# A change to a kernel

A Trainium2 kernel in raw Bass. Each change is traced through the code before it is run; then its result is given, and at the end why.

## The inputs

From the reference program:

~~~python
kernel_name = 'mk_vit_tower_postln_d1_tok_img1024_r4_00a1e9'
~~~

The reference program's inputs, by name, type and shape:

~~~text
x: float32 [8, 3, 256, 256]
L0_tok_scharr: float32 [2, 1, 3, 3]
L0_attn_A_log: float32 [64]
L0_attn_D: float32 [256]
L0_attn_C_re: float32 [256, 64]
L0_attn_C_im: float32 [256, 64]
L0_attn_log_dt: float32 [256]
L0_ffn_Wr1: float32 [256, 64]
L0_ffn_br1: float32 [64]
L0_ffn_Wr2: float32 [64, 8]
L0_ffn_br2: float32 [8]
L0_ffn_Ws1: float32 [256, 1024]
L0_ffn_bs1: float32 [1024]
L0_ffn_Ws2: float32 [1024, 256]
L0_ffn_bs2: float32 [256]
L0_ffn_We1: float32 [8, 256, 1024]
L0_ffn_be1: float32 [8, 1024]
L0_ffn_We2: float32 [8, 1024, 256]
L0_ffn_be2: float32 [8, 256]
~~~

## The kernel

This version passes the check below. Parts that the changes do not touch are left out, as marked.

~~~python
from contextlib import ExitStack
import concourse.bass as bass
import numpy as np
from concourse import mybir
F32 = mybir.dt.float32
F32R = mybir.dt.float32r
I32 = mybir.dt.int32
U32 = mybir.dt.uint32
ALU = mybir.AluOpType
ACT = mybir.ActivationFunctionType
X = mybir.AxisListType.X
P = 128
B, COLORS, L, M = 8, 3, 256, 256
LH = L // P
TILES = B * LH
PAIRS = B // 2
W2 = 2 * M
N_STATE = 64
MP = M // 2
Q = 32
NB = L // Q
GRAY = (0.2989, 0.587, 0.114)
EPS = 1e-5
TOKENS = B * L
E, K_TOP = 8, 2
I, IC = 1024, 8
PAIRS1 = IC // 2
R1 = M // 4
T = 256
SHARED = TOKENS // T
SLOTS = K_TOP * TOKENS // T + E - 1
SLOTS += SLOTS % 2
GR = 8
SMALL = 9 * P + E * E
ZPARTS = 12
SOFT, SOFT2 = 4, 21
def shape_constants():
    pos, freq = np.arange(P)[:, None], np.arange(P)[None, :]
    def waves(n, k):
        ang = np.pi * (n * (2 * k + 1) % (4 * P)) / (2 * P)
        return [np.cos(ang), -np.sin(ang)]
    behind = [w * (pos > 0) for w in waves(pos - P, freq)]
    inverse = [w / P for w in waves(freq, pos)]
    dft = np.stack(waves(pos, freq) + behind + inverse, 1)
    row, col = pos, freq
    bands = [(row - col == dy - 1) for dy in range(3)]
    ramp = np.broadcast_to(col, (P, P))
    seam = np.zeros((P, 2, P))
    seam[0:3, 0, P - 1] = 1
    seam[3:6, 1, 0] = 1
    upto = np.broadcast_to((np.arange(E)[None, :] <= np.arange(E)[:, None]).reshape(1, -1), (P, E * E))
    small = np.concatenate([np.stack(bands + [row == col, row < col, np.ones((P, P)), ramp], 1).reshape(P, -1),
                            seam.reshape(P, -1), upto], 1)
    return np.ascontiguousarray(dft.reshape(P, -1), np.float32), np.ascontiguousarray(small, np.float32)
def front(nc, A, keep):
    hln, xT, scratch = keep["hln"], keep["xT"], keep["scratch"]
    small, eps_t, bank, wr1, br1 = keep["small"], keep["eps"], keep["bank"], keep["wr1"], keep["br1"]
    BAND = [small[:, i * P:(i + 1) * P] for i in range(3)]
    IDENT = small[:, 3 * P:4 * P]
    RAMP = small[:, 6 * P:7 * P]
    SEAM = [small[0:6, (7 + i) * P:(8 + i) * P] for i in range(2)]
    with ExitStack() as ctx:
        def sb(name, shape, dt=F32):
            return ctx.enter_context(nc.sbuf_tensor(name, shape, dt))
        def sem(name):
            return ctx.enter_context(nc.semaphore(name))
        NX = 3
# ... lines 68 to 82 left out
        far = sb("far", [P, MP, NB])
        c_in = sb("c_in", [P, 2, N_STATE])
        d_row = sb("d_row", [1, M])
        zero = sb("zero", [P, SLOTS * T * M // P // ZPARTS])
        taps_k = sb("taps_k", [P, LH, M])
        kf = sb("kf", [P, 2, 3, M])
        prod = sb("prod", [P, 3, 2, 2, W2])
        spec = sb("spec", [P, 3, 2, W2])
        stats = sb("stats", [P, TILES, 6])
        mv = sb("mv", [P, TILES, 2])
        sd = sb("sd", [P, TILES])
        rstd = sb("rstd", [P, TILES])
# ... lines 95 to 104 left out
        s_rows = [sem(f"s_rows{i}") for i in range(PAIRS)]
# ... lines 106 to 114 left out
        s_y = sem("s_y")
        s_stat, s_mv, s_sd, s_rstd = sem("s_stat"), sem("s_mv"), sem("s_sd"), sem("s_rstd")
        s_ln = sem("s_ln")
        s_xt, s_xtc = sem("s_xt"), sem("s_xtc")
        s_r1 = sem("s_r1")
        s_early = keep["s_early"]
        EDGE = [bank[0], bank[1]]
        YB = [bank[2], bank[3]]
        KFB = YB
        SPECTRA = keep["psum"][:, 4:8, :]
        KSUM = [bank[4 + i] for i in range(4)]
# ... lines 126 to 162 left out
        def _(pool):
            pool.memset(gray[:, :, :, 0:1], 0.0).then_inc(s_pad, 1)
            pool.memset(gray[:, :, :, M + 1:M + 2], 0.0).then_inc(s_pad, 1)
            pool.memset(c_decay, 0.0).then_inc(s_cz, 1)
            pool.memset(eps_t[:], EPS).then_inc(s_pad, 1)
            pool.memset(zero[:], 0.0).then_inc(s_pad, 1)
            def sum_filters(n):
                g, lh = n // 2, n % 2
                pool.wait_ge(s_abs, 2 * n + 2)
                pool.tensor_tensor(h[:, lh, g, :], half_abs[:, lh, 0, :], half_abs[:, lh, 1, :],
                                   ALU.add).then_inc(s_h, 1)
            def sum_products(g):
                for k in range(3):
                    pool.wait_ge(s_prod, 6 * g + 2 * k + 2)
                    if g and k == 0:
                        pool.wait_ge(s_y, LH * g)
                    pool.tensor_tensor(spec[:, k, 0, :], prod[:, k, 0, 0, :], prod[:, k, 0, 1, :],
                                       ALU.subtract).then_inc(s_diff, 1)
                    pool.tensor_tensor(spec[:, k, 1, :], prod[:, k, 1, 0, :], prod[:, k, 1, 1, :],
                                       ALU.add).then_inc(s_diff, 1)
                pool.wait_ge(s_diff, 6 * g + 6)
                pool.tensor_tensor(spec[:, 2], spec[:, 1], spec[:, 2], ALU.add).then_inc(s_spec, 1)
            sum_filters(0)
            sum_filters(1)
            sum_filters(2)
            sum_filters(3)
            for g in range(PAIRS):
                sum_products(g)
                if g + 2 < PAIRS:
                    sum_filters(2 * g + 4)
                    sum_filters(2 * g + 5)
# ... lines 194 to 212 left out
            def gray_first(b):
                act.wait_ge(s_image[b % NX], 16 * (b // NX + 1))
                act.activation(gray[:, :, b, 1:M + 1], image[:, b % NX, 0], ACT.Copy,
                               scale=GRAY[0]).then_inc(s_gray1, 1)
# ... lines 217 to 326 left out
            def transposes(g):
                pe.wait_ge(s_ln, g + 1)
                for c in range(2):
                    for t in range(4):
                        mm = pe.transpose(YB[c][:, t * P:(t + 1) * P], hln[:, 4 * g + t, c * P:(c + 1) * P], IDENT)
                    mm.then_inc(s_xt, 1)
# ... lines 333 to 477 left out
def experts(nc, A, keep, out):
    hln, xT, small, eps_t, bank = (keep[k] for k in ("hln", "xT", "small", "eps", "bank"))
# ... lines 480 to 482 left out
    BEFORE, ONES, RAMP = small[:, 4 * P:5 * P], small[:, 5 * P:6 * P], small[:, 6 * P:7 * P]
    IDENT = small[:, 3 * P:4 * P]
    UPTO = small[:, 9 * P:9 * P + E * E].rearrange("p (e f) -> p e f", f=E)
    with ExitStack() as ctx:
        def sb(name, shape, dt=F32):
            return ctx.enter_context(nc.sbuf_tensor(name, shape, dt))
        def sem(name):
            return ctx.enter_context(nc.semaphore(name))
# ... lines 491 to 493 left out
        w2_hi, w2_lo = sb("w2_hi", [P, 2, IC, M], F32R), sb("w2_lo", [P, 2, IC, M], F32R)
        x_hi, x_lo = sb("x_hi", [P, 2, 2, T], F32R), sb("x_lo", [P, 2, 2, T], F32R)
        h1 = keep["scratch"][:].rearrange("p (a t) -> p a t", t=T)
        rows = keep["scratch"][:].rearrange("p (n m) -> p n m", m=M)
        h1_hi, h1_lo = sb("h1_hi", [P, 2, IC, T], F32R), sb("h1_lo", [P, 2, IC, T], F32R)
        xs = sb("xs", [P, 2, 2, M])
        acc = sb("acc", [P, TILES, M])
        y = sb("y", [P, 2, 2, M])
        def rt(name, shape=(P, TILES, E), dt=F32):
            return sb(name, list(shape), dt)
        logit, eq, key, rank = rt("logit"), rt("eq"), rt("key"), rt("rank")
        pick = [rt("pick0"), rt("pick1")]
        best = [rt("best0", (P, TILES)), rt("best1", (P, TILES))]
        both = rt("both")
        col, col2 = rt("col", (P, TILES)), rt("col2", (P, TILES))
        gate_w = rt("gate_w", (P, 2, TILES))
# ... lines 510 to 515 left out
        stats, mv = sb("stats2", [P, TILES, 6]), sb("mv2", [P, TILES, 2])
        sd, rstd = sb("sd2", [P, TILES]), sb("rstd2", [P, TILES])
        s_logit = sem("s_logit")
        s_b1t, s_b1c = sem("s_b1t"), sem("s_b1c")
        s_soft = sem("s_soft")
        s_ro = sem("s_ro")
        s_picked = sem("s_picked")
        s_rank = sem("s_rank")
        s_pos = sem("s_pos")
        s_acc0 = sem("s_acc0")
        s_scat = sem("s_scat")
        s_w1h, s_w1l, s_w2h, s_w2l = sem("s_w1h"), sem("s_w1l"), sem("s_w2h"), sem("s_w2l")
        s_xs = [sem("s_xs0"), sem("s_xs1")]
        s_xt, s_xh, s_xl = sem("s_xt2"), sem("s_xh"), sem("s_xl")
        s_bias = sem("s_bias")
        s_g1, s_silu, s_hhi, s_hlo, s_g2 = sem("s_g1"), sem("s_silu"), sem("s_hhi"), sem("s_hlo"), sem("s_g2")
        s_y = sem("s_y2")
        s_store = [sem("s_store0"), sem("s_store1")]
        s_rows = [sem(f"s_rows2_{i}") for i in range(GR)]
        s_mix, s_used = sem("s_mix"), sem("s_used")
        s_st, s_mv, s_sd, s_rstd, s_fin = sem("s_st2"), sem("s_mv2"), sem("s_sd2"), sem("s_rstd2"), sem("s_fin")
        s_out = sem("s_out")
        G2 = [bank[4], bank[5]]
        XB, RB = bank[6], bank[7]
        xs_d, ys_d = A["xs_d"], A["ys_d"]
        block = ctx.enter_context(nc.Block())
        @block.sync
        def _(sp):
            def load_w1(v, e):
                sp.wait_ge(s_w1l, v)
                sp.dma_start(raw1[:], A["W1"][e].rearrange("(c p) i -> p c i", p=P)).then_inc(s_raw1, 16)
            def load_w2(v, e):
                sp.wait_ge(s_w2l, v)
                sp.dma_start(raw2[:], A["W2"][e].rearrange("(a p) c -> p a c", p=P)).then_inc(s_raw2, 16)
            def load_x(s, par, first=False):
                if not first:
                    sp.wait_ge(s_xt, s - 1)
                sp.dma_start(xs[:, par], xs_d[bass.ds(s * T, T), :].rearrange("(j p) c -> p j c", p=P)
                             ).then_inc(s_xs[par], 16)
            def store_y(s, par):
                sp.wait_ge(s_y, SHARED + s + 1)
                sp.dma_start(ys_d[bass.ds(s * T, T), :].rearrange("(j p) c -> p j c", p=P), y[:, par]
                             ).then_inc(s_store[par], 16)
            def expert_of(s):
                return sp.value_load(slot_e[0:1, bass.ds(s, 1)], min_val=0, max_val=E - 1)
            def slot(s, par, static=True):
                if not static or s + 1 < SLOTS:
                    load_w1(s + 2, expert_of(s + 1))
                    load_x(s + 1, 1 - par, first=static and s == 0)
                load_w2(s + 1, expert_of(s))
                if not static or s >= 2:
                    store_y(s - 2, par)
            sp.wait_ge(s_pos, 1)
            load_w1(1, expert_of(0))
            sp.wait_ge(s_scat, 16 * 2 * TILES)
            load_x(0, 0, first=True)
            slot(0, 0)
            slot(1, 1)
            with sp.Fori(2, SLOTS - 3, 2) as s:
                slot(s, 0, static=False)
                slot(s + 1, 1, static=False)
            for s in range(SLOTS - 2, SLOTS):
                slot(s, s % 2)
            store_y(SLOTS - 2, 0)
            store_y(SLOTS - 1, 1)
            for q in range(4):
                sp.wait_ge(s_fin, q + 1)
                sp.dma_start(out[2 * q:2 * q + 2].rearrange("b (h p) m -> p (b h) m", p=P),
                             acc[:, 4 * q:4 * q + 4, :]).then_inc(s_out, 16)
            sp.wait_ge(s_out, 64)
        @block.gpsimd
        def _(pool):
            for t in range(0, TILES, 4):
                pool.tensor_tensor(acc[:, t:t + 4, :], hln[:, t:t + 4, :],
                                   b2_rows[:, E:E + 1, :].broadcast_to([P, 4, M]), ALU.add).then_inc(s_acc0, 1)
            pool.wait_ge(s_pos, 1)
            for t in range(TILES):
                for k in range(2):
                    pool.indirect_dma_start(xs_d, bass.IndirectOffsetOnAxis(ap=pos[:, k, t:t + 1].bitcast(U32), axis=0),
                                            hln[:, t, :], None).then_inc(s_scat, 16)
            def lo(u, par):
                for j in range(PAIRS1):
                    pool.wait_ge(s_hhi, PAIRS1 * u + j + 1)
                    pool.tensor_tensor(h1_lo[:, par, 2 * j:2 * j + 2, :], h1[:, 2 * j:2 * j + 2, :],
                                       h1_hi[:, par, 2 * j:2 * j + 2, :].bitcast(F32), ALU.subtract).then_inc(s_hlo, 1)
            with pool.Fori(SHARED, SHARED + SLOTS - 1, 2) as u:
                lo(u, 0)
                lo(u + 1, 1)
            for par in range(2):
                pool.wait_ge(s_store[par], 16 * (SLOTS // 2))
            for n in range(2 * TILES):
                if n >= GR:
                    pool.wait_ge(s_mix, n - GR + 1)
                pool.indirect_dma_start(rows[:, n % GR, :], None, ys_d,
                                        bass.IndirectOffsetOnAxis(ap=pos[:, n % 2, n // 2:n // 2 + 1].bitcast(U32), axis=0)
                                        ).then_inc(s_rows[n % GR], 16)
        @block.scalar
        def _(act):
            def w1h(v, par, first=False):
                act.wait_ge(s_raw1, 16 * v + 16)
                if not first:
                    act.wait_ge(s_g1, PAIRS1 * (v + SHARED - 2))
                act.activation(w1_hi[:, par], raw1[:], ACT.Copy).then_inc(s_w1h, 1)
            def w2h(v, par, first=False):
                act.wait_ge(s_raw2, 16 * v + 16)
                if not first:
                    act.wait_ge(s_g2, v + SHARED - 2)
                act.activation(w2_hi[:, par], raw2[:], ACT.Copy).then_inc(s_w2h, 1)
            def xh(u, par, shared, first=False):
                if not first:
                    act.wait_ge(s_g1, PAIRS1 * (u - 1))
                if shared:
                    src = xT[:, :, bass.ds(u * T, T)]
                else:
                    act.wait_ge(s_xt, u - SHARED + 1)
                    src = XB.rearrange("p (c t) -> p c t", c=2)
                act.activation(x_hi[:, par], src, ACT.Copy).then_inc(s_xh, 1)
            def silu(u, par, pairs, bias, shared, first=False):
                for j in pairs:
                    act.wait_ge(s_g1, PAIRS1 * u + j + 1)
                    if not first:
                        act.wait_ge(s_hlo, PAIRS1 * (u - 1) + j + 1)
                    for a in range(2):
                        ic = 2 * j + a
                        ins = act.activation(h1[:, ic, :], bank[j][:, a * T:(a + 1) * T], ACT.Silu,
                                             bias=bias[:, ic:ic + 1])
                    ins.then_inc(s_silu, 1)
                    if shared:
                        act.wait_ge(s_silu, PAIRS1 * u + j + 1)
                        act.activation(h1_hi[:, par, 2 * j:2 * j + 2, :], h1[:, 2 * j:2 * j + 2, :], ACT.Copy
                                       ).then_inc(s_hhi, 1)
            def shared_unit(u, par, first=False):
                b = b1T[:, E * IC:(E + 1) * IC]
                if not first:
                    act.wait_ge(s_g2, u - 1)
                silu(u, par, range(PAIRS1), b, True, first)
            def slot(u, par, last=False):
                s = u - SHARED
                e = act.value_load(slot_e[0:1, bass.ds(s, 1)], min_val=0, max_val=E - 1)
                act.activation(b1_now[:, par, :], b1T[:, bass.ds(e * IC, IC)], ACT.Copy).then_inc(s_bias, 1)
                act.wait_ge(s_bias, s + 1)
                silu(u, par, (0, 1), b1_now[:, par, :], False)
                if not last:
                    w1h(s + 2, par)
                silu(u, par, (2, 3), b1_now[:, par, :], False)
                if not last:
                    xh(u + 1, 1 - par, False)
                w2h(s + 1, 1 - par)
            w1h(0, 0, first=True)
            xh(0, 0, True, first=True)
            xh(1, 1, True, first=True)
            act.wait_ge(s_b1t, 1)
            act.activation(b1T[:], XB[:, 0:(E + 1) * IC], ACT.Copy).then_inc(s_b1c, 1)
            w2h(0, 0, first=True)
            act.wait_ge(s_ro, SOFT)
            act.activation(logit[:], logit[:], ACT.Exp).then_inc(s_soft, 1)
            act.wait_ge(s_ro, SOFT2)
            act.activation(col2[:], col2[:], ACT.Exp, scale=0.5).then_inc(s_soft, 1)
            act.wait_ge(s_pos, 1)
            act.wait_ge(s_b1c, 1)
            shared_unit(0, 0, first=True)
            with act.Fori(1, SHARED - 2, 2) as u:
                shared_unit(u, 1)
                xh(u + 1, 0, True)
                shared_unit(u + 1, 0)
                xh(u + 2, 1, True)
            shared_unit(SHARED - 1, 1)
            w1h(1, 1, first=True)
            xh(SHARED, 0, False)
            with act.Fori(SHARED, SHARED + SLOTS - 3, 2) as u:
                slot(u, 0)
                slot(u + 1, 1)
            slot(SHARED + SLOTS - 2, 0)
            slot(SHARED + SLOTS - 1, 1, last=True)
            for q in range(4):
                act.wait_ge(s_mv, 4 * q + 4)
                act.activation(sd[:, 4 * q:4 * q + 4], mv[:, 4 * q:4 * q + 4, 1], ACT.Sqrt,
                               bias=eps_t[:, 0:1]).then_inc(s_sd, 1)
        @block.tensor
        def _(pe):
            def g1(u, par, wpar, version, first=False):
                pe.wait_ge(s_w1l, version + 1)
                pe.wait_ge(s_xl, u + 1)
                for j in range(PAIRS1):
                    if not first:
                        pe.wait_ge(s_silu, PAIRS1 * (u - 1) + j + 1)
                    for a in range(2):
                        i0 = (2 * j + a) * P
                        parts = [(w, x) for w, x in ((w1_hi, x_hi), (w1_hi, x_lo), (w1_lo, x_hi))]
                        for n, (w, x) in enumerate(parts):
                            for c in range(2):
                                mm = pe.matmul(bank[j][:, a * T:(a + 1) * T], w[:, wpar, c, i0:i0 + P],
                                               x[:, par, c, :], start=(n == 0 and c == 0), stop=(n == 2 and c == 1))
                    mm.then_inc(s_g1, 1)
            def g2(u, par, wpar, version, first=False):
                pe.wait_ge(s_w2l, version + 1)
                if not first:
                    pe.wait_ge(s_y, u - 1)
                pe.wait_ge(s_hlo, PAIRS1 * u + PAIRS1)
                for j in range(2):
                    for ic in range(IC):
                        for n, (h, w) in enumerate(((h1_hi, w2_hi), (h1_hi, w2_lo), (h1_lo, w2_hi))):
                            mm = pe.matmul(G2[par][:, j * M:(j + 1) * M], h[:, par, ic, j * P:(j + 1) * P],
                                           w[:, wpar, ic, :], start=(ic == 0 and n == 0), stop=(ic == IC - 1 and n == 2))
                mm.then_inc(s_g2, 1)
            def transposes(s, par, count, first=False):
                pe.wait_ge(s_xs[par], count)
                if not first:
                    pe.wait_ge(s_xl, SHARED + s)
                for c in range(2):
                    for j in range(2):
                        mm = pe.transpose(XB[:, c * T + j * P:c * T + (j + 1) * P],
                                          xs[:, par, j, c * P:(c + 1) * P], IDENT)
                mm.then_inc(s_xt, 1)
            def slot(s, par, static=True):
                g1(SHARED + s, par, 1 - par, s + 1)
                if not static or s + 1 < SLOTS:
                    transposes(s + 1, 1 - par, 8 * s + (16 if par == 0 else 24))
                if static and s == 0:
                    g2(SHARED - 1, 1, 0, 0)
                else:
                    g2(SHARED + s - 1, 1 - par, par, s)
            pe.transpose(XB[:, 0:(E + 1) * IC], b1_in[:], IDENT[0:(E + 1) * IC, 0:(E + 1) * IC]).then_inc(s_b1t, 1)
            pe.wait_ge(keep["s_relu"], PAIRS)
            for t in range(TILES):
                mm = pe.matmul(RB[:, t * E:(t + 1) * E], r1T[:, t * P:(t + 1) * P], wr2[:], start=True, stop=True)
# ... lines 742 to 751 left out
            g2(0, 0, 0, 0, first=True)
            g1(2, 0, 0, 0)
            g2(1, 1, 0, 0, first=True)
            with pe.Fori(3, SHARED - 2, 2) as u:
                g1(u, 1, 0, 0)
                g2(u - 1, 0, 0, 0)
                g1(u + 1, 0, 0, 0)
                g2(u, 1, 0, 0)
            g1(SHARED - 1, 1, 0, 0)
            transposes(0, 0, 16, first=True)
            g2(SHARED - 2, 0, 0, 0)
            slot(0, 0)
            slot(1, 1)
            with pe.Fori(2, SLOTS - 3, 2) as s:
                slot(s, 0, static=False)
                slot(s + 1, 1, static=False)
            slot(SLOTS - 2, 0)
            slot(SLOTS - 1, 1)
            g2(SHARED + SLOTS - 1, 1, 0, SLOTS)
        @block.vector
        def _(dve):
            done = [0]
            def step(ins):
                done[0] += 1
                ins.then_inc(s_ro, 1)
                dve.wait_ge(s_ro, done[0])
            def w1l(v, par):
                dve.wait_ge(s_w1h, v + 1)
                dve.tensor_tensor(w1_lo[:, par], raw1[:], w1_hi[:, par].bitcast(F32), ALU.subtract).then_inc(s_w1l, 1)
            def w2l(v, par):
                dve.wait_ge(s_w2h, v + 1)
                dve.tensor_tensor(w2_lo[:, par], raw2[:], w2_hi[:, par].bitcast(F32), ALU.subtract).then_inc(s_w2l, 1)
            def xl(u, par, shared):
                dve.wait_ge(s_xh, u + 1)
                src = xT[:, :, bass.ds(u * T, T)] if shared else XB.rearrange("p (c t) -> p c t", c=2)
                dve.tensor_tensor(x_lo[:, par], src, x_hi[:, par].bitcast(F32), ALU.subtract).then_inc(s_xl, 1)
            def h1l(u, par, pairs):
                for j in pairs:
                    dve.wait_ge(s_hhi, PAIRS1 * u + j + 1)
                    dve.tensor_tensor(h1_lo[:, par, 2 * j:2 * j + 2, :], h1[:, 2 * j:2 * j + 2, :],
                                      h1_hi[:, par, 2 * j:2 * j + 2, :].bitcast(F32), ALU.subtract).then_inc(s_hlo, 1)
            def h1h(u, par, pairs):
                dve.wait_ge(s_g2, u - 1)
                for j in pairs:
                    dve.wait_ge(s_silu, PAIRS1 * u + j + 1)
                    dve.tensor_copy(h1_hi[:, par, 2 * j:2 * j + 2, :], h1[:, 2 * j:2 * j + 2, :]).then_inc(s_hhi, 1)
            def y_shared(u, par):
                dve.wait_ge(s_g2, u + 1)
                dve.tensor_tensor(acc[:, bass.ds(2 * u, 2), :], G2[par].rearrange("p (j c) -> p j c", j=2),
                                  acc[:, bass.ds(2 * u, 2), :], ALU.add).then_inc(s_y, 1)
            def y_slot(s, par, first=False):
                dve.wait_ge(s_g2, SHARED + s + 1)
                if not first:
                    dve.wait_ge(s_store[par], 8 * s - 8 * par)
                e = dve.value_load(slot_e[0:1, bass.ds(s, 1)], min_val=0, max_val=E - 1)
                dve.tensor_tensor(y[:, par], G2[par].rearrange("p (j c) -> p j c", j=2),
                                  b2_rows[:, bass.ds(e, 1), :].broadcast_to([P, 2, M]), ALU.add).then_inc(s_y, 1)
            def slot(s, par, static=True):
                if static and s < 2:
                    y_shared(SHARED + s - 2, par)
                else:
                    y_slot(s - 2, par, first=static and s < 4)
                h1h(SHARED + s, par, (0, 1))
                last = static and s == SLOTS - 1
                if not last:
                    w1l(s + 2, par)
                h1h(SHARED + s, par, (2, 3))
                if not last:
                    xl(SHARED + s + 1, 1 - par, False)
                w2l(s + 1, 1 - par)
            def over(ap, n):
                return ap.unsqueeze(2).broadcast_to([P, TILES, n])
            def tiles_of(ap):
                return ap.unsqueeze(1).broadcast_to([P, TILES, E])
            w1l(0, 0)
            xl(0, 0, True)
            xl(1, 1, True)
            dve.wait_ge(s_logit, 1)
            step(dve.tensor_tensor(logit[:], RB[:, 0:128].rearrange("p (t e) -> p t e", e=E), tiles_of(br2[:]), ALU.add))
            step(dve.tensor_scalar(rev[:], RAMP[:, 0:E], -1.0, float(E), ALU.mult, ALU.add))
# ... lines 832 to 846 left out
            step(dve.tensor_tensor(both[:], pick[0][:], pick[1][:], ALU.add))
            step(dve.tensor_reduce(n_exp[:], both[:].rearrange("p t e -> p e t"), X, ALU.add))
            dve.engine_nop().then_inc(s_picked, 1)
            step(dve.tensor_tensor(col2[:], best[1][:], best[0][:], ALU.subtract))
            assert done[0] == SOFT2
            dve.wait_ge(s_soft, 2)
            step(dve.tensor_scalar(col[:], col2[:], 1.0, None, ALU.add))
            step(dve.reciprocal(gate_w[:, 0, :], col[:]))
            step(dve.tensor_tensor(gate_w[:, 1, :], col2[:], gate_w[:, 0, :], ALU.mult))
            dve.wait_ge(s_rank, 1)
            step(dve.tensor_copy(n_exp[:], RB[:, 256:256 + E]))
            step(dve.tensor_scalar(end_e[:], RAMP[:, 0:E], float(T), None, ALU.mult))
# ... lines 859 to 872 left out
            step(dve.tensor_reduce(slot_f[:], cmp[:, 0:SLOTS, :], X, ALU.add))
            step(dve.tensor_scalar(slot_f[:], slot_f[:], float(E - 1), None, ALU.min))
            dve.tensor_copy(slot_e[:], slot_f[:]).then_inc(s_pos, 1)
            dve.wait_ge(s_acc0, 4)
            h1l(0, 0, range(PAIRS1))
            w2l(0, 0)
            h1l(1, 1, range(PAIRS1))
            xl(2, 0, True)
            y_shared(0, 0)
            h1l(2, 0, range(PAIRS1))
            xl(3, 1, True)
            with dve.Fori(3, SHARED - 2, 2) as u:
                y_shared(u - 2, 1)
                h1l(u, 1, range(PAIRS1))
                xl(u + 1, 0, True)
                y_shared(u - 1, 0)
                h1l(u + 1, 0, range(PAIRS1))
                xl(u + 2, 1, True)
            y_shared(SHARED - 3, 1)
            h1l(SHARED - 1, 1, range(PAIRS1))
            w1l(1, 1)
            xl(SHARED, 0, False)
            for s in range(4):
                slot(s, s % 2)
            with dve.Fori(4, SLOTS - 3, 2) as s:
                slot(s, 0, static=False)
                slot(s + 1, 1, static=False)
            for s in range(SLOTS - 2, SLOTS):
                slot(s, s % 2)
            y_slot(SLOTS - 2, 0)
            y_slot(SLOTS - 1, 1)
            for q in range(4):
                for t in range(4 * q, 4 * q + 4):
                    for k in range(2):
                        n = 2 * t + k
                        dve.wait_ge(s_rows[n % GR], 16 * (n // GR + 1))
                        if k:
                            dve.wait_ge(s_mix, n)
                        dve.scalar_tensor_tensor(acc[:, t, :], rows[:, n % GR, :], gate_w[:, k, t:t + 1],
                                                 acc[:, t, :], ALU.mult, ALU.add).then_inc(s_mix, 1)
                for t in range(4 * q, 4 * q + 4):
                    dve.wait_ge(s_mix, 2 * t + 2)
                    dve.bn_stats(stats[:, t, :], acc[:, t, :]).then_inc(s_st, 1)
                for t in range(4 * q, 4 * q + 4):
                    dve.wait_ge(s_st, t + 1)
                    dve.bn_aggr(mv[:, t, :], stats[:, t, :]).then_inc(s_mv, 1)
                dve.wait_ge(s_sd, q + 1)
                dve.reciprocal(rstd[:, 4 * q:4 * q + 4], sd[:, 4 * q:4 * q + 4]).then_inc(s_rstd, 1)
                dve.wait_ge(s_rstd, q + 1)
                for t in range(4 * q, 4 * q + 4):
                    ts = dve.tensor_scalar(acc[:, t, :], acc[:, t, :], mv[:, t, 0:1], rstd[:, t:t + 1],
                                           ALU.subtract, ALU.mult)
                ts.then_inc(s_fin, 1)
def build(nc, A, out):
    with ExitStack() as ctx:
        def sb(name, shape, dt=F32):
            return ctx.enter_context(nc.sbuf_tensor(name, shape, dt))
        keep = {"hln": sb("hln", [P, TILES, M]), "xT": sb("xT", [P, 2, TOKENS]),
                "small": sb("small", [P, SMALL]), "eps": sb("eps", [P, 1]),
                "raw1": sb("raw1", [P, 2, I]), "raw2": sb("raw2", [P, IC, M]),
                "scratch": sb("scratch", [P, TOKENS]), "wr1": sb("wr1", [P, 2, R1]), "br1": sb("br1", [R1, 1]),
                "wr2": sb("wr2", [R1, E]), "br2": sb("br2", [P, E]), "b1_in": sb("b1_in", [(E + 1) * IC, P]),
                "b2_rows": sb("b2_rows", [P, E + 1, M])}
        keep["psum"] = ctx.enter_context(nc.psum_tensor("psum", [P, 8, 512], F32))[:]
        keep["bank"] = [keep["psum"][:, i, :] for i in range(8)]
        for n in ("s_raw1", "s_raw2", "s_zero", "s_early", "s_relu"):
            keep[n] = ctx.enter_context(nc.semaphore(n))
        front(nc, A, keep)
        experts(nc, A, keep, out)
def kernel(**inputs):
# ... lines 943 to 952 left out
    arrays, A = {}, {}
    for n, a in tables.items():
        arrays[f"in_{n}_dram"] = np.ascontiguousarray(a)
        A[n] = nc.dram_tensor(f"in_{n}_dram", a.shape, mybir.dt.from_np(a.dtype), kind="ExternalInput").ap()
    for n in ("xs_d", "ys_d"):
        A[n] = nc.dram_tensor(n, (SLOTS * T, M), F32, kind="Internal").ap()
    out = nc.dram_tensor("out_dram", (B, L, M), F32, kind="ExternalOutput").ap()
    build(nc, A, out)
    r = run_bass_kernel_spmd(nc, [arrays], core_ids=[0])
    return r.results[0]["out_dram"]
~~~

## The check

Each version is built for the chip and then run in the instruction-level simulator with its race detector on. The run must end, and the outputs must be finite and agree with the reference within bounds. A version can fail by a data race, a semaphore race, a deadlock, NaN or inf, wrong values, a read of memory that it has not written, or a refusal by the build. The simulator fills memory that was never written with NaN and refuses most reads of bytes that still belong to an earlier tile.

## Change 1, to the kernel above

~~~diff
--- before.py
+++ after.py
@@ -28,12 +28,16 @@
 R1 = M // 4
 T = 256
 SHARED = TOKENS // T
+FIRST = SHARED // 2
 SLOTS = K_TOP * TOKENS // T + E - 1
-SLOTS += SLOTS % 2
+LAST = FIRST + SLOTS
+UNITS = SHARED + SLOTS
+assert SLOTS % 2 == 1 and FIRST % 2 == 0
 GR = 8
 SMALL = 9 * P + E * E
+XS_ROWS = (SLOTS + 1) * T
 ZPARTS = 12
-SOFT, SOFT2 = 4, 21
+SOFT, GAP = 4, 21
 def shape_constants():
     pos, freq = np.arange(P)[:, None], np.arange(P)[None, :]
     def waves(n, k):
@@ -83,7 +87,7 @@
         far = sb("far", [P, MP, NB])
         c_in = sb("c_in", [P, 2, N_STATE])
         d_row = sb("d_row", [1, M])
-        zero = sb("zero", [P, SLOTS * T * M // P // ZPARTS])
+        zero = sb("zero", [P, XS_ROWS * M // P // ZPARTS])
         taps_k = sb("taps_k", [P, LH, M])
         kf = sb("kf", [P, 2, 3, M])
         prod = sb("prod", [P, 3, 2, 2, W2])
@@ -494,11 +498,11 @@
         w2_hi, w2_lo = sb("w2_hi", [P, 2, IC, M], F32R), sb("w2_lo", [P, 2, IC, M], F32R)
         x_hi, x_lo = sb("x_hi", [P, 2, 2, T], F32R), sb("x_lo", [P, 2, 2, T], F32R)
         h1 = keep["scratch"][:].rearrange("p (a t) -> p a t", t=T)
-        rows = keep["scratch"][:].rearrange("p (n m) -> p n m", m=M)
         h1_hi, h1_lo = sb("h1_hi", [P, 2, IC, T], F32R), sb("h1_lo", [P, 2, IC, T], F32R)
-        xs = sb("xs", [P, 2, 2, M])
+        rows = sb("rows", [P, GR, M])
+        xs = rows[:, 0:4, :].rearrange("p (a j) m -> p a j m", a=2)
+        y = rows[:, 4:8, :].rearrange("p (a j) m -> p a j m", a=2)
         acc = sb("acc", [P, TILES, M])
-        y = sb("y", [P, 2, 2, M])
         def rt(name, shape=(P, TILES, E), dt=F32):
             return sb(name, list(shape), dt)
         logit, eq, key, rank = rt("logit"), rt("eq"), rt("key"), rt("rank")
@@ -538,6 +542,7 @@
         G2 = [bank[4], bank[5]]
         XB, RB = bank[6], bank[7]
         xs_d, ys_d = A["xs_d"], A["ys_d"]
+        BATCHES = ((0, 8), (8, 12), (12, 14), (14, 16))
         block = ctx.enter_context(nc.Block())
         @block.sync
         def _(sp):
@@ -553,13 +558,15 @@
                 sp.dma_start(xs[:, par], xs_d[bass.ds(s * T, T), :].rearrange("(j p) c -> p j c", p=P)
                              ).then_inc(s_xs[par], 16)
             def store_y(s, par):
-                sp.wait_ge(s_y, SHARED + s + 1)
+                sp.wait_ge(s_y, FIRST + s + 1)
                 sp.dma_start(ys_d[bass.ds(s * T, T), :].rearrange("(j p) c -> p j c", p=P), y[:, par]
                              ).then_inc(s_store[par], 16)
             def expert_of(s):
                 return sp.value_load(slot_e[0:1, bass.ds(s, 1)], min_val=0, max_val=E - 1)
             def slot(s, par, static=True):
-                if not static or s + 1 < SLOTS:
+                if static and s + 1 == SLOTS:
+                    load_w1(s + 2, E)
+                else:
                     load_w1(s + 2, expert_of(s + 1))
                     load_x(s + 1, 1 - par, first=static and s == 0)
                 load_w2(s + 1, expert_of(s))
@@ -567,22 +574,22 @@
                     store_y(s - 2, par)
             sp.wait_ge(s_pos, 1)
             load_w1(1, expert_of(0))
-            sp.wait_ge(s_scat, 16 * 2 * TILES)
+            sp.wait_ge(s_scat, 16 * K_TOP * TILES)
             load_x(0, 0, first=True)
             slot(0, 0)
             slot(1, 1)
-            with sp.Fori(2, SLOTS - 3, 2) as s:
+            with sp.Fori(2, SLOTS - 2, 2) as s:
                 slot(s, 0, static=False)
                 slot(s + 1, 1, static=False)
-            for s in range(SLOTS - 2, SLOTS):
-                slot(s, s % 2)
-            store_y(SLOTS - 2, 0)
-            store_y(SLOTS - 1, 1)
-            for q in range(4):
-                sp.wait_ge(s_fin, q + 1)
-                sp.dma_start(out[2 * q:2 * q + 2].rearrange("b (h p) m -> p (b h) m", p=P),
-                             acc[:, 4 * q:4 * q + 4, :]).then_inc(s_out, 16)
-            sp.wait_ge(s_out, 64)
+            slot(SLOTS - 1, 0)
+            load_w2(SLOTS + 1, E)
+            store_y(SLOTS - 2, 1)
+            store_y(SLOTS - 1, 0)
+            for n, (t0, t1) in enumerate(BATCHES):
+                sp.wait_ge(s_fin, n + 1)
+                sp.dma_start(out[t0 // 2:t1 // 2].rearrange("b (h p) m -> p (b h) m", p=P), acc[:, t0:t1, :]
+                             ).then_inc(s_out, 16)
+            sp.wait_ge(s_out, 16 * len(BATCHES))
         @block.gpsimd
         def _(pool):
             for t in range(0, TILES, 4):
@@ -598,11 +605,12 @@
                     pool.wait_ge(s_hhi, PAIRS1 * u + j + 1)
                     pool.tensor_tensor(h1_lo[:, par, 2 * j:2 * j + 2, :], h1[:, 2 * j:2 * j + 2, :],
                                        h1_hi[:, par, 2 * j:2 * j + 2, :].bitcast(F32), ALU.subtract).then_inc(s_hlo, 1)
-            with pool.Fori(SHARED, SHARED + SLOTS - 1, 2) as u:
+            with pool.Fori(FIRST, LAST - 1, 2) as u:
                 lo(u, 0)
                 lo(u + 1, 1)
+            lo(LAST - 1, 0)
             for par in range(2):
-                pool.wait_ge(s_store[par], 16 * (SLOTS // 2))
+                pool.wait_ge(s_store[par], 16 * ((SLOTS + 1 - par) // 2))
             for n in range(2 * TILES):
                 if n >= GR:
                     pool.wait_ge(s_mix, n - GR + 1)
@@ -614,21 +622,21 @@
             def w1h(v, par, first=False):
                 act.wait_ge(s_raw1, 16 * v + 16)
                 if not first:
-                    act.wait_ge(s_g1, PAIRS1 * (v + SHARED - 2))
+                    act.wait_ge(s_g1, PAIRS1 * (v + FIRST - 2))
                 act.activation(w1_hi[:, par], raw1[:], ACT.Copy).then_inc(s_w1h, 1)
             def w2h(v, par, first=False):
                 act.wait_ge(s_raw2, 16 * v + 16)
                 if not first:
-                    act.wait_ge(s_g2, v + SHARED - 2)
+                    act.wait_ge(s_g2, v + FIRST - 2)
                 act.activation(w2_hi[:, par], raw2[:], ACT.Copy).then_inc(s_w2h, 1)
-            def xh(u, par, shared, first=False):
+            def xh(u, par, group=None, first=False):
                 if not first:
                     act.wait_ge(s_g1, PAIRS1 * (u - 1))
-                if shared:
-                    src = xT[:, :, bass.ds(u * T, T)]
+                if group is None:
+                    act.wait_ge(s_xt, u - FIRST + 1)
+                    src = XB.rearrange("p (c t) -> p c t", c=2)
                 else:
-                    act.wait_ge(s_xt, u - SHARED + 1)
-                    src = XB.rearrange("p (c t) -> p c t", c=2)
+                    src = xT[:, :, group * T:(group + 1) * T]
                 act.activation(x_hi[:, par], src, ACT.Copy).then_inc(s_xh, 1)
             def silu(u, par, pairs, bias, shared, first=False):
                 for j in pairs:
@@ -649,48 +657,52 @@
                 if not first:
                     act.wait_ge(s_g2, u - 1)
                 silu(u, par, range(PAIRS1), b, True, first)
-            def slot(u, par, last=False):
-                s = u - SHARED
+            def slot(s, par, last=False):
+                u = FIRST + s
                 e = act.value_load(slot_e[0:1, bass.ds(s, 1)], min_val=0, max_val=E - 1)
                 act.activation(b1_now[:, par, :], b1T[:, bass.ds(e * IC, IC)], ACT.Copy).then_inc(s_bias, 1)
                 act.wait_ge(s_bias, s + 1)
                 silu(u, par, (0, 1), b1_now[:, par, :], False)
-                if not last:
-                    w1h(s + 2, par)
+                w1h(s + 2, par)
                 silu(u, par, (2, 3), b1_now[:, par, :], False)
-                if not last:
-                    xh(u + 1, 1 - par, False)
+                xh(u + 1, 1 - par, FIRST if last else None)
                 w2h(s + 1, 1 - par)
             w1h(0, 0, first=True)
-            xh(0, 0, True, first=True)
-            xh(1, 1, True, first=True)
+            xh(0, 0, 0, first=True)
+            xh(1, 1, 1, first=True)
             act.wait_ge(s_b1t, 1)
             act.activation(b1T[:], XB[:, 0:(E + 1) * IC], ACT.Copy).then_inc(s_b1c, 1)
             w2h(0, 0, first=True)
             act.wait_ge(s_ro, SOFT)
             act.activation(logit[:], logit[:], ACT.Exp).then_inc(s_soft, 1)
-            act.wait_ge(s_ro, SOFT2)
-            act.activation(col2[:], col2[:], ACT.Exp, scale=0.5).then_inc(s_soft, 1)
-            act.wait_ge(s_pos, 1)
             act.wait_ge(s_b1c, 1)
             shared_unit(0, 0, first=True)
-            with act.Fori(1, SHARED - 2, 2) as u:
-                shared_unit(u, 1)
-                xh(u + 1, 0, True)
-                shared_unit(u + 1, 0)
-                xh(u + 2, 1, True)
-            shared_unit(SHARED - 1, 1)
+            act.wait_ge(s_ro, GAP)
+            act.activation(col2[:], col2[:], ACT.Tanh, scale=0.25).then_inc(s_soft, 1)
+            xh(2, 0, 2)
+            shared_unit(1, 1)
+            xh(3, 1, 3)
+            shared_unit(2, 0)
             w1h(1, 1, first=True)
-            xh(SHARED, 0, False)
-            with act.Fori(SHARED, SHARED + SLOTS - 3, 2) as u:
-                slot(u, 0)
-                slot(u + 1, 1)
-            slot(SHARED + SLOTS - 2, 0)
-            slot(SHARED + SLOTS - 1, 1, last=True)
-            for q in range(4):
-                act.wait_ge(s_mv, 4 * q + 4)
-                act.activation(sd[:, 4 * q:4 * q + 4], mv[:, 4 * q:4 * q + 4, 1], ACT.Sqrt,
-                               bias=eps_t[:, 0:1]).then_inc(s_sd, 1)
+            act.wait_ge(s_pos, 1)
+            shared_unit(3, 1)
+            xh(FIRST, 0)
+            slot(0, 0)
+            slot(1, 1)
+            with act.Fori(2, SLOTS - 2, 2) as s:
+                slot(s, 0)
+                slot(s + 1, 1)
+            slot(SLOTS - 1, 0, last=True)
+            act.wait_ge(s_hlo, PAIRS1 * LAST)
+            for u in range(LAST, UNITS):
+                shared_unit(u, u % 2)
+                if u == LAST:
+                    w2h(SLOTS + 1, 0)
+                if u + 1 < UNITS:
+                    xh(u + 1, (u + 1) % 2, u + 1 - SLOTS)
+            for t0, t1 in BATCHES:
+                act.wait_ge(s_mv, t1)
+                act.activation(sd[:, t0:t1], mv[:, t0:t1, 1], ACT.Sqrt, bias=eps_t[:, 0:1]).then_inc(s_sd, 1)
         @block.tensor
         def _(pe):
             def g1(u, par, wpar, version, first=False):
@@ -721,20 +733,20 @@
             def transposes(s, par, count, first=False):
                 pe.wait_ge(s_xs[par], count)
                 if not first:
-                    pe.wait_ge(s_xl, SHARED + s)
+                    pe.wait_ge(s_xl, FIRST + s)
                 for c in range(2):
                     for j in range(2):
                         mm = pe.transpose(XB[:, c * T + j * P:c * T + (j + 1) * P],
                                           xs[:, par, j, c * P:(c + 1) * P], IDENT)
                 mm.then_inc(s_xt, 1)
             def slot(s, par, static=True):
-                g1(SHARED + s, par, 1 - par, s + 1)
+                g1(FIRST + s, par, 1 - par, s + 1)
                 if not static or s + 1 < SLOTS:
                     transposes(s + 1, 1 - par, 8 * s + (16 if par == 0 else 24))
                 if static and s == 0:
-                    g2(SHARED - 1, 1, 0, 0)
+                    g2(FIRST - 1, 1, 0, 0)
                 else:
-                    g2(SHARED + s - 1, 1 - par, par, s)
+                    g2(FIRST + s - 1, 1 - par, par, s)
             pe.transpose(XB[:, 0:(E + 1) * IC], b1_in[:], IDENT[0:(E + 1) * IC, 0:(E + 1) * IC]).then_inc(s_b1t, 1)
             pe.wait_ge(keep["s_relu"], PAIRS)
             for t in range(TILES):
@@ -752,22 +764,21 @@
             g2(0, 0, 0, 0, first=True)
             g1(2, 0, 0, 0)
             g2(1, 1, 0, 0, first=True)
-            with pe.Fori(3, SHARED - 2, 2) as u:
-                g1(u, 1, 0, 0)
-                g2(u - 1, 0, 0, 0)
-                g1(u + 1, 0, 0, 0)
-                g2(u, 1, 0, 0)
-            g1(SHARED - 1, 1, 0, 0)
+            g1(3, 1, 0, 0)
             transposes(0, 0, 16, first=True)
-            g2(SHARED - 2, 0, 0, 0)
+            g2(2, 0, 0, 0)
             slot(0, 0)
             slot(1, 1)
-            with pe.Fori(2, SLOTS - 3, 2) as s:
+            with pe.Fori(2, SLOTS - 2, 2) as s:
                 slot(s, 0, static=False)
                 slot(s + 1, 1, static=False)
-            slot(SLOTS - 2, 0)
-            slot(SLOTS - 1, 1)
-            g2(SHARED + SLOTS - 1, 1, 0, SLOTS)
+            slot(SLOTS - 1, 0)
+            g1(LAST, 1, 0, SLOTS + 1)
+            g2(LAST - 1, 0, 1, SLOTS)
+            for u in range(LAST + 1, UNITS):
+                g1(u, u % 2, 0, SLOTS + 1)
+                g2(u - 1, (u - 1) % 2, 0, SLOTS + 1)
+            g2(UNITS - 1, (UNITS - 1) % 2, 0, SLOTS + 1)
         @block.vector
         def _(dve):
             done = [0]
@@ -781,9 +792,9 @@
             def w2l(v, par):
                 dve.wait_ge(s_w2h, v + 1)
                 dve.tensor_tensor(w2_lo[:, par], raw2[:], w2_hi[:, par].bitcast(F32), ALU.subtract).then_inc(s_w2l, 1)
-            def xl(u, par, shared):
+            def xl(u, par, group=None):
                 dve.wait_ge(s_xh, u + 1)
-                src = xT[:, :, bass.ds(u * T, T)] if shared else XB.rearrange("p (c t) -> p c t", c=2)
+                src = XB.rearrange("p (c t) -> p c t", c=2) if group is None else xT[:, :, group * T:(group + 1) * T]
                 dve.tensor_tensor(x_lo[:, par], src, x_hi[:, par].bitcast(F32), ALU.subtract).then_inc(s_xl, 1)
             def h1l(u, par, pairs):
                 for j in pairs:
@@ -795,12 +806,12 @@
                 for j in pairs:
                     dve.wait_ge(s_silu, PAIRS1 * u + j + 1)
                     dve.tensor_copy(h1_hi[:, par, 2 * j:2 * j + 2, :], h1[:, 2 * j:2 * j + 2, :]).then_inc(s_hhi, 1)
-            def y_shared(u, par):
+            def y_shared(u, group):
                 dve.wait_ge(s_g2, u + 1)
-                dve.tensor_tensor(acc[:, bass.ds(2 * u, 2), :], G2[par].rearrange("p (j c) -> p j c", j=2),
-                                  acc[:, bass.ds(2 * u, 2), :], ALU.add).then_inc(s_y, 1)
+                dve.tensor_tensor(acc[:, 2 * group:2 * group + 2, :], G2[u % 2].rearrange("p (j c) -> p j c", j=2),
+                                  acc[:, 2 * group:2 * group + 2, :], ALU.add).then_inc(s_y, 1)
             def y_slot(s, par, first=False):
-                dve.wait_ge(s_g2, SHARED + s + 1)
+                dve.wait_ge(s_g2, FIRST + s + 1)
                 if not first:
                     dve.wait_ge(s_store[par], 8 * s - 8 * par)
                 e = dve.value_load(slot_e[0:1, bass.ds(s, 1)], min_val=0, max_val=E - 1)
@@ -808,24 +819,21 @@
                                   b2_rows[:, bass.ds(e, 1), :].broadcast_to([P, 2, M]), ALU.add).then_inc(s_y, 1)
             def slot(s, par, static=True):
                 if static and s < 2:
-                    y_shared(SHARED + s - 2, par)
+                    y_shared(FIRST + s - 2, FIRST + s - 2)
                 else:
                     y_slot(s - 2, par, first=static and s < 4)
-                h1h(SHARED + s, par, (0, 1))
-                last = static and s == SLOTS - 1
-                if not last:
-                    w1l(s + 2, par)
-                h1h(SHARED + s, par, (2, 3))
-                if not last:
-                    xl(SHARED + s + 1, 1 - par, False)
+                h1h(FIRST + s, par, (0, 1))
+                w1l(s + 2, par)
+                h1h(FIRST + s, par, (2, 3))
+                xl(FIRST + s + 1, 1 - par, FIRST if static and s == SLOTS - 1 else None)
                 w2l(s + 1, 1 - par)
             def over(ap, n):
                 return ap.unsqueeze(2).broadcast_to([P, TILES, n])
             def tiles_of(ap):
                 return ap.unsqueeze(1).broadcast_to([P, TILES, E])
             w1l(0, 0)
-            xl(0, 0, True)
-            xl(1, 1, True)
+            xl(0, 0, 0)
+            xl(1, 1, 1)
             dve.wait_ge(s_logit, 1)
             step(dve.tensor_tensor(logit[:], RB[:, 0:128].rearrange("p (t e) -> p t e", e=E), tiles_of(br2[:]), ALU.add))
             step(dve.tensor_scalar(rev[:], RAMP[:, 0:E], -1.0, float(E), ALU.mult, ALU.add))
@@ -847,12 +855,11 @@
             step(dve.tensor_tensor(both[:], pick[0][:], pick[1][:], ALU.add))
             step(dve.tensor_reduce(n_exp[:], both[:].rearrange("p t e -> p e t"), X, ALU.add))
             dve.engine_nop().then_inc(s_picked, 1)
-            step(dve.tensor_tensor(col2[:], best[1][:], best[0][:], ALU.subtract))
-            assert done[0] == SOFT2
-            dve.wait_ge(s_soft, 2)
-            step(dve.tensor_scalar(col[:], col2[:], 1.0, None, ALU.add))
-            step(dve.reciprocal(gate_w[:, 0, :], col[:]))
-            step(dve.tensor_tensor(gate_w[:, 1, :], col2[:], gate_w[:, 0, :], ALU.mult))
+            step(dve.tensor_tensor(col2[:], best[0][:], best[1][:], ALU.subtract))
+            assert done[0] == GAP
+            dve.wait_ge(s_acc0, 4)
+            h1l(0, 0, range(PAIRS1))
+            w2l(0, 0)
             dve.wait_ge(s_rank, 1)
             step(dve.tensor_copy(n_exp[:], RB[:, 256:256 + E]))
             step(dve.tensor_scalar(end_e[:], RAMP[:, 0:E], float(T), None, ALU.mult))
@@ -873,56 +880,84 @@
             step(dve.tensor_reduce(slot_f[:], cmp[:, 0:SLOTS, :], X, ALU.add))
             step(dve.tensor_scalar(slot_f[:], slot_f[:], float(E - 1), None, ALU.min))
             dve.tensor_copy(slot_e[:], slot_f[:]).then_inc(s_pos, 1)
-            dve.wait_ge(s_acc0, 4)
-            h1l(0, 0, range(PAIRS1))
-            w2l(0, 0)
+            dve.wait_ge(s_soft, 2)
+            for k in range(2):
+                step(dve.tensor_scalar(gate_w[:, k, :], col2[:], 0.5 - k, 0.5, ALU.mult, ALU.add))
             h1l(1, 1, range(PAIRS1))
-            xl(2, 0, True)
+            xl(2, 0, 2)
             y_shared(0, 0)
             h1l(2, 0, range(PAIRS1))
-            xl(3, 1, True)
-            with dve.Fori(3, SHARED - 2, 2) as u:
-                y_shared(u - 2, 1)
-                h1l(u, 1, range(PAIRS1))
-                xl(u + 1, 0, True)
-                y_shared(u - 1, 0)
-                h1l(u + 1, 0, range(PAIRS1))
-                xl(u + 2, 1, True)
-            y_shared(SHARED - 3, 1)
-            h1l(SHARED - 1, 1, range(PAIRS1))
+            xl(3, 1, 3)
             w1l(1, 1)
-            xl(SHARED, 0, False)
+            y_shared(1, 1)
+            h1l(3, 1, range(PAIRS1))
+            xl(FIRST, 0)
             for s in range(4):
                 slot(s, s % 2)
-            with dve.Fori(4, SLOTS - 3, 2) as s:
+            with dve.Fori(4, SLOTS - 2, 2) as s:
                 slot(s, 0, static=False)
                 slot(s + 1, 1, static=False)
-            for s in range(SLOTS - 2, SLOTS):
-                slot(s, s % 2)
-            y_slot(SLOTS - 2, 0)
-            y_slot(SLOTS - 1, 1)
-            for q in range(4):
-                for t in range(4 * q, 4 * q + 4):
-                    for k in range(2):
-                        n = 2 * t + k
-                        dve.wait_ge(s_rows[n % GR], 16 * (n // GR + 1))
-                        if k:
-                            dve.wait_ge(s_mix, n)
-                        dve.scalar_tensor_tensor(acc[:, t, :], rows[:, n % GR, :], gate_w[:, k, t:t + 1],
-                                                 acc[:, t, :], ALU.mult, ALU.add).then_inc(s_mix, 1)
-                for t in range(4 * q, 4 * q + 4):
-                    dve.wait_ge(s_mix, 2 * t + 2)
+            slot(SLOTS - 1, 0)
+            def mix(t):
+                for k in range(K_TOP):
+                    n = K_TOP * t + k
+                    dve.wait_ge(s_rows[n % GR], 16 * (n // GR + 1))
+                    if k:
+                        dve.wait_ge(s_mix, n)
+                    dve.scalar_tensor_tensor(acc[:, t, :], rows[:, n % GR, :], gate_w[:, k, t:t + 1],
+                                             acc[:, t, :], ALU.mult, ALU.add).then_inc(s_mix, 1)
+            def moments(t0, t1):
+                for t in range(t0, t1):
                     dve.bn_stats(stats[:, t, :], acc[:, t, :]).then_inc(s_st, 1)
-                for t in range(4 * q, 4 * q + 4):
+                for t in range(t0, t1):
                     dve.wait_ge(s_st, t + 1)
                     dve.bn_aggr(mv[:, t, :], stats[:, t, :]).then_inc(s_mv, 1)
-                dve.wait_ge(s_sd, q + 1)
-                dve.reciprocal(rstd[:, 4 * q:4 * q + 4], sd[:, 4 * q:4 * q + 4]).then_inc(s_rstd, 1)
-                dve.wait_ge(s_rstd, q + 1)
-                for t in range(4 * q, 4 * q + 4):
+            def normalise(n):
+                t0, t1 = BATCHES[n]
+                dve.wait_ge(s_sd, n + 1)
+                dve.reciprocal(rstd[:, t0:t1], sd[:, t0:t1]).then_inc(s_rstd, 1)
+                dve.wait_ge(s_rstd, n + 1)
+                for t in range(t0, t1):
                     ts = dve.tensor_scalar(acc[:, t, :], acc[:, t, :], mv[:, t, 0:1], rstd[:, t:t + 1],
                                            ALU.subtract, ALU.mult)
                 ts.then_inc(s_fin, 1)
+            h = SHARED // 2
+            y_slot(SLOTS - 2, 1)
+            h1l(LAST, LAST % 2, range(PAIRS1))
+            w2l(SLOTS + 1, 0)
+            xl(LAST + 1, 0, h + 1)
+            y_slot(SLOTS - 1, 0)
+            h1l(LAST + 1, 0, range(PAIRS1))
+            xl(LAST + 2, 1, h + 2)
+            y_shared(LAST, h)
+            for t in range(0, 4):
+                mix(t)
+            h1l(LAST + 2, 1, range(PAIRS1))
+            xl(LAST + 3, 0, h + 3)
+            y_shared(LAST + 1, h + 1)
+            for t in range(4, 8):
+                mix(t)
+            h1l(LAST + 3, 0, range(PAIRS1))
+            dve.wait_ge(s_mix, K_TOP * 8)
+            moments(0, 8)
+            dve.wait_ge(s_y, LAST + 2)
+            for t in range(8, 12):
+                mix(t)
+            dve.wait_ge(s_mix, K_TOP * 12)
+            moments(8, 12)
+            normalise(0)
+            y_shared(LAST + 2, h + 2)
+            dve.wait_ge(s_y, LAST + 3)
+            for t in range(12, 16):
+                mix(t)
+            dve.wait_ge(s_mix, K_TOP * 16)
+            normalise(1)
+            moments(12, 14)
+            normalise(2)
+            y_shared(LAST + 3, h + 3)
+            dve.wait_ge(s_y, LAST + 4)
+            moments(14, 16)
+            normalise(3)
 def build(nc, A, out):
     with ExitStack() as ctx:
         def sb(name, shape, dt=F32):
@@ -955,7 +990,7 @@
         arrays[f"in_{n}_dram"] = np.ascontiguousarray(a)
         A[n] = nc.dram_tensor(f"in_{n}_dram", a.shape, mybir.dt.from_np(a.dtype), kind="ExternalInput").ap()
     for n in ("xs_d", "ys_d"):
-        A[n] = nc.dram_tensor(n, (SLOTS * T, M), F32, kind="Internal").ap()
+        A[n] = nc.dram_tensor(n, (XS_ROWS, M), F32, kind="Internal").ap()
     out = nc.dram_tensor("out_dram", (B, L, M), F32, kind="ExternalOutput").ap()
     build(nc, A, out)
     r = run_bass_kernel_spmd(nc, [arrays], core_ids=[0])
~~~

### Trace

1. Hunks in order.
- Constants: FIRST, LAST, UNITS, XS_ROWS, GAP; SLOTS becomes odd.
- `zero` is sized from XS_ROWS.
- `rows` leaves `scratch`; `xs` and `y` become views of it.
- BATCHES replaces four equal output batches.
- sync: the shared weights are loaded again at the end; new loop ends and waits.
- gpsimd: loop over FIRST..LAST, one tail `lo`, new `s_store` counts.
- scalar: four shared units, the slots, four shared units; Tanh replaces Exp; `s_pos` wait later.
- tensor: same order, new tail.
- vector: h1l(0) before the rank work, new gate formula, new tail with mix, moments, normalise.
- DRAM `xs_d`, `ys_d` have XS_ROWS rows.

2. Constants. SHARED = 2048/256 = 8, FIRST = 4, SLOTS = 16+7 = 23, LAST = 27, UNITS = 31, XS_ROWS = 24*256, the old row count. `zero` keeps 1024 columns. Rounded-up group counts total at most 16+7 = 23 slots, so 23 suffice. SBUF: `rows` adds 8192 B per partition; `xs` and `y` release 4096 each. Net zero.

3. Do the loop ends cover the right trips? The old ends were 21, 29, 31 and 6, for last trips 20, 28, 30 and 5, always one past the last start: consistent with an exclusive end. Now `Fori(2, SLOTS - 2, 2)` runs 2..20 and covers slots 2..21, leaving 22. `pool.Fori(FIRST, LAST - 1, 2)` with 26 runs 4..24, covers 4..25, and `lo(LAST - 1, 0)` does 26. This end is looser than the others; an inclusive end would break it. The largest runtime index is `expert_of(s + 2)` = 22 at s = 20, inside 23.

4. `scratch` is written earlier: shared_unit(0) no longer follows `s_pos`. If `r1T` lies in `scratch` (its definition is left out), could a router matmul still be reading it? Scalar first does `act.wait_ge(s_ro, SOFT)`. Vector's first step comes after `dve.wait_ge(s_logit, 1)`. The router matmuls precede that increment as used by the logits read, and PE matmuls complete in program order, per the Trainium skill's TensorE page. Closed.

5. Early vector order: GAP step, `s_acc0`, h1l(0), w2l(0), then `s_rank`. Can this cycle? h1l(0) needs scalar's unit 0, which needs g1(0), whose `s_w1l` and `s_xl` counts come earlier on vector. If PE does its rank work first, `s_picked` is already incremented. w2h(0) precedes the Exp. No cycle; PE lines 742 to 751 are left out.

6. Gate. Old weight 0 was 1/(1+exp(0.5(b1-b0))). New is 0.5+0.5*tanh(0.25(b0-b1)), equal; k=1 gives 0.5-0.5*tanh. GAP stays 21 since the subtract is the same step. Vector waits `s_soft` 2 before reading `col2`. Whether lines 859 to 872 reuse `col2` while Tanh is pending is left out.

7. Units 1 to 4. shared_unit(2) waits `s_g2` 1: g2(0) needs `s_hlo` 4 and `s_w2l` 1, both present. g1(2) needs `s_xl` 3: xl(2) follows h1l(1). w1l(1,1) needs w1h(1,1), after shared_unit(2) and raw1 at 32; sync's load_w1(1) waits `s_pos` and `s_w1l` 1. xl(4) needs xh(4), which waits `s_g1` 12 and `s_xt` 1; transposes(0) waits the scatter through load_x. g2(2) waits `s_y` 1 and `s_hlo` 12, both met. Slot 0: w1h(2,0) waits `s_g1` 16, so units 0..3 have finished with parity 0. These advance.

8. Middle trip s = 10: g1(14,0,1,11), transposes(11) at count 96 = 6 loads of odd slots, g2(13,1,0,10), version 10 for slot 9. Vector y_slot(8) waits `s_store[0]` 64, stores of 0,2,4,6. store_y(8) waits `s_y` 13 = 4+8+1. Consistent.

9. Last slot. Sync at 22: load_w1(24,E) waits `s_w1l` 24, from w1l(23) in slot 21. Scalar w1h(24,0) waits `s_g1` 104, units 0..25, hence version 22's last use. xh(27,1,4) waits 104 too. w2h(23,1) waits `s_g2` 25. load_w2(24) waits `s_w2l` 24, from w2l(23). All sources lie earlier on their queues.

10. `s_hhi` and `s_hlo` change incrementing engine. Into the tail: pool's lo(26) brings `s_hlo` to 108 and `act.wait_ge(s_hlo, PAIRS1 * LAST)` waits exactly that, so scalar's increments start after vector's 108th `s_hhi`. Vector's h1l(27) waits `s_hhi` 109, after that. Into the slots: h1h(4) follows h1l(3), which waited `s_hhi` 16; pool waits 17. Ordered both ways.

11. Tail deadlock test. y_slot(21): `s_g2` 26, store 160 = ten odd stores. h1l(27): unit 27 needs g1(27) with `s_w1l` 25 and `s_xl` 28, both given in slot 22. w2l(24): w2h(24) waits `s_g2` 26. xl(28): xh(28) waits `s_g1` 108. y_slot(22): `s_g2` 27 from g2(26), `s_w2l` 24; store 176 = 11 even stores. h1l(28), then y_shared(27,4) with `s_g2` 28 from g2(27), `s_w2l` 25, `s_hlo` 112. g2(29) needs `s_y` 28, the y_shared(27) increment; g2(30) needs 29. g1(30) needs `s_xl` 31 from xl(30), before mix(4). Nothing waits on later work.

12. WAR of operands in the tail. h1_lo parity 1 in h1l(29): g2(27) is finished because y_shared(27) waited. Parity 0 in h1l(30): y_shared(28) waited `s_g2` 29. h1_hi: shared_unit waits `s_g2` u-1, so g2(u-2) is done. h1: silu waits `s_hlo` of unit u-1. Banks 4 and 5 alternate and `s_y` u-1 frees each before PE writes. No collision is found.

13. `rows` aliasing. Pool waits `s_store[0]` at 16*12 and `s_store[1]` at 16*11: 12 even and 11 odd slots. That covers all `y` reads and `ys_d` writes. Each parity's stores are serial, because y_slot waits the previous one, so partial DMA counts cannot mix. `xs` is last read by transposes(22), before g1(27) and g2(26), hence before y_slot(22) and store 22. Closed by `pool.wait_ge(s_store[par], ...)`.

14. acc. Unit 27+i adds group 4+i. mix(8..11) uses groups 4, 5, after `s_y` 29. mix(12..15) follows `s_y` 30; tiles 14 and 15 get mix first and y_shared(30) later, after `s_mix` 32. Addition commutes and moments(14,16) waits `s_y` 31. mix(0..7) uses units 0..3, ordered through `s_y` to g2 to `s_g2`. Gathers n >= 8 wait `s_mix` n-7, and vector needs no gather beyond that window.

15. Statistics. `s_mv` reaches 8, 12, 14, 16; scalar waits those same values; `s_sd` counts 1..4 match normalise. normalise(1) follows moments(8,12). Output slices 0:4, 4:6, 6:7, 7:8 match tiles. `s_out` 64 is unchanged.

16. Weighing. No printed line yields a race, stall or wrong value. The riskiest new access is the gather into `rows` over `xs` and `y`, closed by the two `s_store` waits at 192 and 176. Remaining doubt is the pool loop's end 26 and the unseen routing lines. The forecast is a pass.

Verdict before the run: it passes the check (chance of passing: 83 in 100).

### Result

The version passed the check.

## Why change 1 passed

A near version failed with a semaphore race:

~~~text
SemaphoreRace: DVE (I-3807) increments semaphore 177:s_hlo from 108 to 109 and is not ordered after Activation (I-1803)'s wait for it >= 106, which can be met by Pool (I-1271) (incremented it to 106) and also by this update: on hardware the wait may pass after either.
~~~

From that version to this one:

~~~diff
--- before.py
+++ after.py
@@ -694,4 +694,5 @@
                 slot(s + 1, 1)
             slot(SLOTS - 1, 0, last=True)
+            act.wait_ge(s_hlo, PAIRS1 * LAST)
             for u in range(LAST, UNITS):
                 shared_unit(u, u % 2)
~~~

`s_hlo` has two incrementing engines, and the riskiest place is the handover after the last slot. With PAIRS1 = 4 and LAST = 27, Pool's `lo(LAST - 1, 0)` takes the count from 104 to 108, then vector's `h1l(LAST, ...)` raises it to 109. Scalar's `silu` for unit 27 waits `PAIRS1 * (u - 1) + j + 1`: 105 at j = 0, 106 at j = 1.

In the near version, scalar needed only 105 before issuing j = 0, whose `h1_hi` copy raises `s_hhi` to 109. That is all `h1l` waits for at j = 0. Vector's increment, which the message lists as 108 to 109, was therefore not ordered after scalar's wait for 106. Had Pool been slow, vector's increment could have stood in for Pool's 106th, and scalar would overwrite `h1` pair 1 while Pool still read it (not run).

`act.wait_ge(s_hlo, PAIRS1 * LAST)` waits for 108 before unit 27. Vector cannot increment until scalar raises `s_hhi` to 109, which now follows that wait, so only Pool's increments can complete 108. The later waits 105 to 108 are then already satisfied. The rule, from the message: a wait must not be meetable by a different, unordered increment.

The unchanged kernel had no Pool-to-vector handover here: its shared units all came before the slots.

On a chip. No chip run of this version is shown, and a pass in the simulator leaves that open.

The trace in hindsight. The forecast was right. Step 10 decided it: it found the change of incrementing engine, quoted the 108 wait and placed vector's wait for `s_hhi` 109 after it. It did not spell out that the in-loop wait for 106 would otherwise be exposed. Step 16 ranked the gather into `rows` as riskiest, yet the near version shows the `s_hlo` handover was the delicate place.

Step 3 inferred the exclusive loop end from older ends; the result supports it. Step 4 supposed where `r1T` lies, and steps 4, 5 and 6 rested partly on left-out lines; the simulator's pass leaves those without complaint on its run.

To carry over. When a change hands a counting semaphore from one engine's increments to another's, check that each wait on the old counts, or the old engine's increments that it counts, is ordered before the new engine's first increment, so that no wait on the old counts can be met by the new engine.
